# A change to a kernel

A Trainium2 kernel in raw Bass. Each change is traced through the code before it is run; then its result is given, and at the end why.

## The inputs

From the reference program:

~~~python
kernel_name = 'mk_conv_seq_d1_conv_nchw16_5d5294'
~~~

The reference program's inputs, by name, type and shape:

~~~text
x: float32 [16, 16, 197, 768]
L0_conv_down_w: float32 [192, 768]
L0_conv_down_b: float32 [192]
L0_conv_ldw_w: float32 [192, 1, 3, 3]
L0_conv_lpw_w: float32 [192, 192]
L0_conv_lnorm_g: float32 [192]
L0_conv_lnorm_b: float32 [192]
L0_conv_tdw_w: float32 [192, 1, 3]
L0_conv_tpw_w: float32 [192, 192]
L0_conv_tmlp_w1: float32 [384, 192]
L0_conv_tmlp_b1: float32 [384]
L0_conv_tmlp_w2: float32 [192, 384]
L0_conv_tmlp_b2: float32 [192]
L0_conv_tnorm_g: float32 [192]
L0_conv_tnorm_b: float32 [192]
L0_conv_attn_in_w: float32 [576, 192]
L0_conv_attn_in_b: float32 [576]
L0_conv_attn_out_w: float32 [192, 192]
L0_conv_attn_out_b: float32 [192]
L0_conv_aproj_w: float32 [192, 192]
L0_conv_aproj_b: float32 [192]
L0_conv_anorm_g: float32 [192]
L0_conv_anorm_b: float32 [192]
L0_conv_gate_w1: float32 [192, 384]
L0_conv_gate_b1: float32 [192]
L0_conv_gate_w2: float32 [576, 192]
L0_conv_gate_b2: float32 [576]
L0_conv_up_w: float32 [768, 192]
L0_conv_up_b: float32 [768]
L0_conv_cls_w: float32 [768, 192]
L0_conv_cls_b: float32 [768]
~~~

## The kernel

This version passes the check below. Parts that the changes do not touch are left out, as marked.

~~~python
from contextlib import ExitStack
import concourse.bass as bass
from concourse import mybir
F32 = mybir.dt.float32
U32 = mybir.dt.uint32
ACT = mybir.ActivationFunctionType
ALU = mybir.AluOpType
AX = mybir.AxisListType
B, T, SIDE, C, A = 16, 16, 14, 768, 192
HW = SIDE * SIDE
PT = 2 * HW
HA = A // 2
KC = C // 128
PAIRS = T // 2
NPAIR = B * PAIRS
HID = 2 * A
KH = HID // 128
TOPK, HEADS = 8, 4
# ... lines 19 to 49 left out
def after(engine, clip, step):
    steps = CHAIN[engine]
    return clip * len(steps) + (steps.index(step) + 1)
def build(nc, xp, xcls, wdown, w96, wsetup, wcls, w2, aout, v96, v48, v128, consts, out, outcls):
    ds = bass.ds
    with ExitStack() as ctx:
        def sb(name, shape, dt=F32):
            return ctx.enter_context(nc.sbuf_tensor(name, shape, dt))
        def sem(name):
            return ctx.enter_context(nc.semaphore(name))
# ... lines 60 to 66 left out
        VP = sb("VP", [128, KH + 2 * KC])
# ... lines 68 to 86 left out
        NRM = sb("NRM", [HA, 4, PAIRS, PT])
# ... lines 88 to 96 left out
        RY = sb("RY", [HA, 2, PT])
        RT = sb("RT", [HA, 2, PT])
        FT = sb("FT", [HA, 2, PT])
        FU = sb("FU", [HA, 2, 2, PT])
        FS = sb("FS", [HA, 2, B * T])
# ... lines 102 to 105 left out
        G = sb("G", [HA, 2, 2, NANC])
# ... lines 107 to 125 left out
        GG = sb("GG", [HA, 6])
        GB = sb("GB", [HA, 6])
        GC = sb("GC", [HA, 2])
# ... lines 129 to 140 left out
        delta_ready = sem("delta_ready")
# ... lines 142 to 146 left out
        gathered = sem("gathered")
# ... lines 148 to 154 left out
        sq_summed = sem("sq_summed")
        w1_done = sem("w1_done")
# ... lines 157 to 160 left out
        rs_first = sem("rs_first")
        rs_square = sem("rs_square")
        newton_a = sem("newton_a")
# ... lines 164 to 169 stand in the diff
        up_done = sem("up_done")
        resid = sem("resid")
        chain_pe = sem("chain_pe")
        chain_act = sem("chain_act")
        chain_dve = sem("chain_dve")
        cls_loaded = sem("cls_loaded")
# ... lines 176 to 181 left out
        def hold(eng, semaphore, value):
            eng.wait_ge(semaphore, value)
            eng.sem_inc(holds, 1)
# ... lines 185 to 199 left out
        def _(sp):
            for h in range(2):
                sp.sem_inc(stored[h], 16)
            for dst, src in ((WD[:], wdown), (W[:], w96), (XC[0:HA].rearrange("p k n -> p (k n)")[:, 0:NSETUP], wsetup),
                             (W2[:], w2), (AOUT[:], aout), (VA[:], v96), (VH[:], v48), (VP[:], v128),
                             (CST[:], consts)):
                sp.dma_start(dst, src).then_inc(wts_loaded, 16)
            def load_xa(s):
                for h in range(2):
                    sp.wait_ge(xa_used, 2 * s + (h + 1))
                    sp.dma_start(XA[:, HK * h:HK * h + HK, :], xp[s, :, HK * h:HK * h + HK, :]).then_inc(xa_loaded[h], 16)
            def load_xc(k):
                for h in range(2):
                    sp.wait_ge(stored[h], 16 * k + 16)
                    sp.dma_start(XC[:, HK * h:HK * h + HK, :], xp[k, :, HK * h:HK * h + HK, :]).then_inc(xc_loaded[h], 16)
            def store(k):
                for h in range(2):
                    sp.wait_ge(resid, KC * k + (HK * (h + 1) + 2))
                    sp.dma_start(out[k, :, HK * h:HK * h + HK, :], XC[:, HK * h:HK * h + HK, :]).then_inc(stored[h], 16)
            AHEAD = PAIRS + 2
            for s in range(AHEAD):
# ... lines 221 to 233 stand in the diff
                sp.wait_ge(stored[h], 16 * NPAIR + 16)
            sp.dma_start(XC[0:HA].rearrange("p k n -> p (k n)")[:, 0:2 * C], wcls).then_inc(cls_loaded, 16)
            sp.wait_ge(cls_out, KC)
            sp.dma_start(outcls, XA[:].rearrange("p k n -> p (k n)")[:, 0:KC * B * T]).then_inc(cls_stored, 16)
            sp.wait_ge(cls_stored, 16)
        @block.tensor
        def _(pe):
# ... lines 241 to 254 left out
            pe.sem_inc(xa_used, 2)
            for done in (w1_done, w2_done, stats_done):
                pe.sem_inc(done, 1)
            pe.wait_ge(setup_act, 1)
            pe.wait_ge(setup_dve, 7)
            def down_start(s):
                pe.wait_ge(h_ready, KH * s)
            def down_blocks(s, blocks):
# ... lines 263 to 270 left out
            def down(s):
                down_start(s)
                down_blocks(s, range(KC))
            def local(s):
                pe.wait_ge(conv_gelu, 2 * s + 2)
                pe.wait_ge(trans_out, 2 * s + 1)
                for m in range(2):
                    for h in range(2):
                        mm = nc.tensor.matmul(PS[0:HA, 2 + m, 0:PT], LPW[:, h, HA * m:HA * m + HA], GL[:, h, :],
                                              start=(h == 0), stop=(h == 1))
                mm.then_inc(lpw_done, 1)
            def salience(s):
                pe.wait_ge(abs_summed, s + 1)
                pe.wait_ge(newton_a, s)
                nc.tensor.matmul(PS[0:1, 7, 0:PT], ONES[:, 0:1], ADS[:], start=True, stop=True).then_inc(sal_ready, 1)
            def hidden(s, blocks=range(KH), with_a=True):
# ... lines 287 to 291 left out
                for m in blocks:
# ... lines 293 to 295 left out
                    mm.then_inc(w1_done, 1)
            def transition(s):
                pe.wait_ge(local_out, s + 1)
                for k in range(KH):
                    pe.wait_ge(h_ready, KH * s + (KH + k + 1))
                    for m in range(2):
                        mm = nc.tensor.matmul(PS[0:HA, 2 + m, 0:PT], W2[:, k, HA * m:HA * m + HA], H1[:, k, :],
                                              start=(k == 0), stop=(k == KH - 1))
                mm.then_inc(w2_done, 1)
            def stats(s, with_a=True):
                for n in range(2):
                    pe.wait_ge(sq_summed, 2 * s + (n + 2))
                    if n and with_a:
                        pe.wait_ge(topk_step, 5 * s + 10)
                    mm = nc.tensor.matmul(PS[0:HA, 6 + n, 0:PT], ONES[:, 0:HA], SQS[:, n, :], start=True, stop=True)
                mm.then_inc(stats_done, 1)
            def up_block(k, m):
                pe.wait_ge(resid, KC * k + (m + 1))
                for h in range(2):
# ... lines 315 to 326 stand in the diff
                for part in range(2):
                    for hd in range(HEADS):
                        col = part * A + hd * DH
                        for h in range(2):
                            mm = nc.tensor.matmul(PS[0:DH, 4 + part, hd * NANC:(hd + 1) * NANC], AIN[:, h, col:col + DH],
                                                  TOK[:, h, :], start=(h == 0), stop=(h == 1))
                mm.then_inc(chain_pe, 1)
            def values(c):
                pe.wait_ge(chain_dve, after("dve", c, "q"))
# ... lines 336 to 338 left out
            def scores(c):
                pe.wait_ge(chain_dve, after("dve", c, "k"))
# ... lines 341 to 343 left out
            def turn(c):
                pe.wait_ge(chain_act, after("act", c, "v"))
                pe.wait_ge(chain_dve, after("dve", c, "prob"))
# ... lines 347 to 349 left out
            def mix(c):
                pe.wait_ge(chain_dve, after("dve", c, "turned"))
# ... lines 352 to 355 left out
            def attn_out(c):
                pe.wait_ge(chain_dve, after("dve", c, "mixed"))
# ... lines 358 to 362 left out
            def anchors(c):
                pe.wait_ge(chain_dve, after("dve", c, "out"))
# ... lines 365 to 369 left out
            def mean_gate1(c):
                pe.wait_ge(chain_dve, after("dve", c, "ap_scaled"))
# ... lines 372 to 378 left out
            def anchor_var(c):
                pe.wait_ge(chain_act, after("act", c, "square"))
# ... lines 381 to 383 left out
            def gate2(c):
                pe.wait_ge(chain_act, after("act", c, "gelu"))
                for q in range(6):
                    for h in range(2):
# ... lines 388 to 453 stand in the diff
            pe.wait_ge(cls_mean, 1)
            WC = XC[0:HA].rearrange("p k n -> p (k n)")[:, 0:2 * C].rearrange("p (h n) -> p h n", h=2)
            for m in range(KC):
                pe.wait_ge(resid, KC * NPAIR + 2)
                if m >= 2:
                    pe.wait_ge(cls_out, m - 1)
                for h in range(2):
                    mm = nc.tensor.matmul(PS[:, 4 + m % 2, 0:B * T], WC[:, h, 128 * m:128 * m + 128], FS[:, h, :],
# ... lines 462 to 464 left out
        def _(act):
            act.sem_inc(h_ready, KH)
            act.sem_inc(trans_out, 1)
            act.wait_ge(setup_pe, 2)
            act.wait_ge(consts_set, 4)
            nc.scalar.activation(W1P[:], PS[0:HA, 0:2, 0:HID], ACT.Identity).then_inc(setup_act, 1)
# ... lines 471 to 477 stand in the diff
                                         PS[0:HA, h, 0:PT].rearrange("p (f r c) -> p f r c", f=2, c=SIDE),
                                         ACT.Identity, bias=vec("down_b")[:, h:h + 1]).then_inc(ph_ready, 1)
            def take_abs(s, b, j):
                act.wait_ge(delta_ready, 2 * s + 2)
                hold(act, abs_summed, s)
                for h in range(2):
                    nc.scalar.activation(AD[:, h, :], DL[:, h, ds(2 * j + 1, 2), :].rearrange("p f n -> p (f n)"), ACT.Abs,
                                         accum_out=DPS[:, h, b & 1, ds(j, 1)]).then_inc(abs_ready, 1)
            def take_local(s, j):
                act.wait_ge(lpw_done, s + 1)
                hold(act, fused, s + 1)
                nc.scalar.activation(NRM[:, 0:2, j, :], halves(2), ACT.Identity).then_inc(local_out, 1)
# ... lines 490 to 498 stand in the diff
                    nc.scalar.activation(H1[:, m, :], PS[:, (0, 1, 6)[m], 0:PT], ACT.Gelu,
                                         bias=VP[:, m:m + 1]).then_inc(h_ready, 1)
            def take_transition(s, j):
                hold(act, w2_done, s + 2)
                for h in range(2):
                    nc.scalar.activation(NRM[:, 2 + h, j, :], PS[0:HA, 2 + h, 0:PT], ACT.Identity,
                                         bias=vec("mlp_b2")[:, h:h + 1]).then_inc(trans_out, 1)
                act.wait_ge(trans_out, 2 * s + 3)
                hold(act, sq_summed, 2 * s + 2)
                nc.scalar.activation(SQ[:], NRM[:, 2:4, j, :], ACT.Square).then_inc(sq_ready, 1)
            def conv_gelus(s):
                act.wait_ge(conv_taps, 18 * s + 18)
                act.wait_ge(lpw_done, s)
                for h in range(2):
                    nc.scalar.activation(GL[:, h, :].rearrange("p (f r c) -> p f r c", f=2, c=SIDE),
                                         window(CV, h, 0), ACT.Gelu).then_inc(conv_gelu, 1)
# ... lines 515 to 523 stand in the diff
            def attn_exp(c):
                act.wait_ge(chain_dve, after("dve", c, "shifted"))
                nc.scalar.activation(S[:], S[:], ACT.Exp).then_inc(chain_act, 1)
            def anchor_squares(c):
                act.wait_ge(chain_dve, after("dve", c, "centred"))
                nc.scalar.activation(ASQ[:], XCN[:], ACT.Square).then_inc(chain_act, 1)
            def gate_gelu(c):
                act.wait_ge(chain_dve, after("dve", c, "gate1"))
                nc.scalar.activation(GH[:], GH[:], ACT.Gelu).then_inc(chain_act, 1)
            def gate_exp(c):
                act.wait_ge(chain_dve, after("dve", c, "gshift"))
                nc.scalar.activation(GT[:], GT[:], ACT.Exp).then_inc(chain_act, 1)
            def anchor_rsqrt(c):
                act.wait_ge(chain_pe, after("pe", c, "var"))
# ... lines 538 to 602 stand in the diff
                pool.wait_ge(abs_ready, 2 * s + 2)
                pool.wait_ge(sal_ready, s)
                nc.gpsimd.tensor_tensor(ADS[:], AD[:, 0, :], AD[:, 1, :], ALU.add).then_inc(abs_summed, 1)
            def sum_squares(s, n):
                pool.wait_ge(sq_ready, 2 * s + (n + 1))
                pool.wait_ge(stats_done, s + 1)
                nc.gpsimd.tensor_tensor(SQS[:, n, :], SQ[:, 0, :], SQ[:, 1, :], ALU.add).then_inc(sq_summed, 1)
# ... lines 610 to 614 left out
            def gather(s, b, j):
                pool.wait_ge(topk_step, 5 * s + 5)
                for f, frame in tokens(s):
                    for r, token in enumerate(frame):
                        last = nc.gpsimd.tensor_copy(G[:, b & 1, :, ds((2 * j + f) * TOPK + r, 1)],
                                                     PD[:, s & 1, :, ds(token + f * HW, 1)])
                last.then_inc(gathered, 1)
            def scatter(k, j):
                pool.wait_ge(fused, k + (PAIRS + 1))
                for f, frame in tokens(k):
                    for r, token in enumerate(frame):
# ... lines 626 to 654 stand in the diff
        def _(dve):
            v = nc.vector
            dve.sem_inc(newton_a, 1)
            dve.sem_inc(normed, 1)
            dve.sem_inc(fused, PAIRS)
            dve.sem_inc(resid, 2)
            dve.sem_inc(up_done, 2 * KC)
            v.memset(EPSC[:], EPS)
            v.memset(ONES[:], 1.0 / A).then_inc(consts_set, 1)
            dve.wait_ge(consts_set, 4)
            dve.wait_ge(wts_loaded, 16 * (WEIGHT_LOADS - 1))
            v.tensor_reduce(WM[0:HA, 0:2], LPW, AX.X, ALU.add)
            v.tensor_reduce(WM[:, 2:2 + KH], W2[:], AX.X, ALU.add).then_inc(setup_dve, 1)
            dve.wait_ge(setup_dve, 1)
            v.tensor_scalar(WM[:, 2:2 + KH], WM[:, 2:2 + KH], 1.0 / A, None, ALU.mult).then_inc(setup_dve, 1)
            v.tensor_scalar(WM[0:HA, 0:2], WM[0:HA, 0:2], 1.0 / A, None, ALU.mult).then_inc(setup_dve, 1)
# ... lines 671 to 676 left out
            v.tensor_tensor(vec("mlp_b2"), vec("mlp_b2"), PS[0:HA, 2, 0:1].to_broadcast([HA, 2]), ALU.subtract).then_inc(setup_dve, 1)
            def delta(s, b, j):
                dve.wait_ge(ph_ready, 2 * s + 2)
                here = ph_base(j & 1)
                before = here if isinstance(j, int) and j == 0 else ph_base(1 - (j & 1)) + FP
                for f, prev in ((0, before), (1, here)):
                    v.tensor_tensor(DL[:, :, ds(2 * j + 1 + f, 1), :].rearrange("p h f (r c) -> p h (f r) c", c=SIDE),
                                    frame2(PH, here + f * FP), frame2(PH, prev), ALU.subtract).then_inc(delta_ready, 1)
            def anchor_source(s, j):
                dve.wait_ge(gathered, s)
                for f in range(2):
                    dve.wait_ge(delta_ready, 2 * s + (f + 1))
                    v.tensor_tensor(PD[:, s & 1, :, f * HW:(f + 1) * HW].rearrange("p h (r c) -> p h r c", c=SIDE),
# ... lines 690 to 699 stand in the diff
                            tap = v.tensor_scalar(TV[:, h, :], src, TDW[:, h, 0:1], None, ALU.mult)
                        else:
                            dve.wait_ge(tconv_taps, 6 * s + (2 * k + h - 1))
                            tap = v.scalar_tensor_tensor(out=TV[:, h, :], in0=src, scalar=TDW[:, h, k:k + 1],
                                                         in1=TV[:, h, :], op0=ALU.mult, op1=ALU.add)
                        tap.then_inc(tconv_taps, 1)
            def conv_taps_of(s, j, first, last):
                for step in range(first, last):
# ... lines 708 to 710 left out
                    if k == 0:
                        if h == 0:
                            dve.wait_ge(conv_gelu, 2 * s)
                        tap = v.tensor_scalar(dst, src, LDW[:, h, 0:1], None, ALU.mult)
                    else:
                        dve.wait_ge(conv_taps, 18 * s + (step - 1))
                        tap = v.scalar_tensor_tensor(out=dst, in0=src, scalar=LDW[:, h, k:k + 1], in1=dst,
                                                     op0=ALU.mult, op1=ALU.add)
                    tap.then_inc(conv_taps, 1)
            def frame_sums(k):
                dve.wait_ge(scattered, k + 2)
                v.tensor_reduce(FS[:, :, ds(2 * k, 2)], FU[:, k & 1, :, :].rearrange("p h (f n) -> p h f n", f=2), AX.X, ALU.add)
            def residual(k, m):
                dve.wait_ge(up_done, KC * k + (m + 1 + 2 * KC))
                if m % HK == 0:
                    dve.wait_ge(xc_loaded[m // HK], 16 * k + 16)
                v.scalar_tensor_tensor(out=XC[:, m, :], in0=PS[:, 4 + m % 2, 0:PT], scalar=VP[:, KH + m:KH + m + 1],
                                       in1=XC[:, m, :], op0=ALU.add, op1=ALU.add).then_inc(resid, 1)
            def topk(s):
                hold(dve, sal_ready, s + 1)
# ... lines 731 to 733 left out
                for f in range(2):
                    sal = PS[0:1, 7, f * HW:(f + 1) * HW]
                    hold(dve, topk_step, 5 * s + 2)
                    v.max_index(IDN[:, f * TOPK:(f + 1) * TOPK], MX[:, f, :], sal).then_inc(topk_step, 1)
                dve.wait_ge(topk_step, 5 * s + 4)
# ... lines 739 to 766 stand in the diff
            def clip_delta(c):
                link(v.tensor_reduce(GIN[:, 0:2], DPS[:, :, c & 1, :], AX.X, ALU.add), c, "dp")
                link(v.tensor_scalar(GIN[:, 0:2], GIN[:, 0:2], 1.0 / (T * HW), None, ALU.mult), c, "dp_scaled")
                dve.wait_ge(gathered, PAIRS * c + (PAIRS + 1))
                link(v.tensor_copy(TOK[:], G[:, c & 1, :, :]), c, "tok")
            def take_heads(c):
                dve.wait_ge(chain_pe, after("pe", c, "qk"))
                for part, dst, step in ((0, QH, "q"), (1, KHD, "k")):
                    link(v.tensor_tensor(dst[:], PS[0:DH, 4 + part, 0:HEADS * NANC].rearrange("p (h n) -> p h n", h=HEADS),
                                         VH[:, part, :].unsqueeze(2).to_broadcast([DH, HEADS, NANC]), ALU.add), c, step)
            def softmax_top(c):
                dve.wait_ge(chain_pe, after("pe", c, "scores"))
# ... lines 779 to 785 left out
            def softmax_end(c):
                dve.wait_ge(chain_act, after("act", c, "exp"))
# ... lines 788 to 791 left out
            def take_turned(c):
                dve.wait_ge(chain_pe, after("pe", c, "turned"))
                link(v.tensor_copy(ST[:], PS[:, 4, 0:HEADS * NANC].rearrange("p (h n) -> p h n", h=HEADS)), c, "turned")
            def take_mixed(c):
                dve.wait_ge(chain_pe, after("pe", c, "mixed"))
                link(v.tensor_tensor(OH[:], PS[0:DH, 5, 0:HEADS * NANC].rearrange("p (h n) -> p h n", h=HEADS),
                                     VH[:, 2, :].unsqueeze(2).to_broadcast([DH, HEADS, NANC]), ALU.add), c, "mixed")
            def take_projected(c, bank, dst, bias, step):
                dve.wait_ge(chain_pe, after("pe", c, step))
# ... lines 801 to 806 left out
            def centre(c):
                dve.wait_ge(chain_pe, after("pe", c, "mean_gate1"))
                link(v.tensor_tensor(XCN[:], A2[:], PS[0:HA, 4, 0:NANC].unsqueeze(1).to_broadcast([HA, 2, NANC]),
                                     ALU.subtract), c, "centred")
                link(v.tensor_tensor(GH[:], vec("gate_b1"), PS[0:HA, 4, 256:258], ALU.add), c, "gate1")
            three = [HA, 3, 2]
            g3 = GT[:].rearrange("p (g h) -> p g h", h=2)
            def gates_top(c):
                dve.wait_ge(chain_pe, after("pe", c, "gate2"))
                link(v.tensor_tensor(GT[:], vec("gate_b2"), PS[0:HA, 4, 300:306], ALU.add), c, "gate2")
                link(v.tensor_tensor(GM[:], GT[:, 0:2], GT[:, 2:4], ALU.max), c, "gmax1")
                link(v.tensor_tensor(GM[:], GM[:], GT[:, 4:6], ALU.max), c, "gmax2")
                link(v.tensor_tensor(g3, g3, GM[:].unsqueeze(1).to_broadcast(three), ALU.subtract), c, "gshift")
            def gates_end(c):
                dve.wait_ge(chain_act, after("act", c, "gate_exp"))
# ... lines 822 to 827 left out
                link(v.tensor_tensor(GC[:], GB[:, 0:2], GB[:, 2:4], ALU.add), c, "const1")
                link(v.tensor_tensor(GC[:], GC[:], GB[:, 4:6], ALU.add), c, "const2")
            def anchor_norm(c):
                dve.wait_ge(chain_act, after("act", c, "rsqrt_sq"))
                link(v.scalar_tensor_tensor(out=AT[:], in0=PS[0:HA, 5, 0:NANC], scalar=EPSC[:], in1=AT[:],
                                            op0=ALU.add, op1=ALU.mult), c, "newton1")
                link(v.tensor_scalar(AT[:], AT[:], -0.5, 1.5, ALU.mult, ALU.add), c, "newton2")
                link(v.tensor_tensor(AY[:], AY[:], AT[:], ALU.mult), c, "newton3")
# ... lines 836 to 918 stand in the diff
            for m in range(KC):
                dve.wait_ge(cls_mm, m + 1)
                v.scalar_tensor_tensor(out=XK[:, m, :], in0=PS[:, 4 + m % 2, 0:B * T],
                                       scalar=VP[:, KH + KC + m:KH + KC + m + 1], in1=XK[:, m, :],
                                       op0=ALU.add, op1=ALU.add).then_inc(cls_out, 1)
# ... lines 924 to 967 left out
~~~

## The check

Each version is built for the chip and then run in the instruction-level simulator with its race detector on. The run must end, and the outputs must be finite and agree with the reference within bounds. A version can fail by a data race, a semaphore race, a deadlock, NaN or inf, wrong values, a read of memory that it has not written, or a refusal by the build. The simulator fills memory that was never written with NaN and refuses most reads of bytes that still belong to an earlier tile. The race detector takes semaphore waits and drains, with what follows from them, as order. Queue order serves between TensorE's matmuls and transposes, except in the row-tile case below; on another engine it does not order a compute instruction's write after an earlier compute instruction's read, whatever the distance. It also counts as data races, when nothing orders them, two engines on one PSUM bank and 32-partition quadrant, reads included; two matmuls from different row tiles of one tiling mode into one bank and quadrant; and two Pool instructions in which different Q7 cores both read or both write the same 16 partitions, the cores being counted from each operand's start partition. A wait on an engine's compute instruction covers its earlier compute instructions. Most reads of SBUF or PSUM bytes last written under another tensor's name are refused, padding included.

## Change 1, to the kernel above

~~~diff
--- before.py
+++ after.py
@@ -164,6 +164,7 @@
         newton_b = sem("newton_b")
         newton_c = sem("newton_c")
         normed = sem("normed")
+        normed_trans = sem("normed_trans")
         weighted = sem("weighted")
         fused = sem("fused")
         scattered = sem("scattered")
@@ -221,13 +222,15 @@
                 load_xa(s)
                 if s == 1:
                     sp.wait_ge(setup_pe, 2)
+                    load_xc(0)
             with sp.Fori(0, NPAIR - AHEAD) as k:
-                load_xc(k)
                 load_xa(k + AHEAD)
                 store(k)
-            with sp.Fori(NPAIR - AHEAD, NPAIR) as k:
-                load_xc(k)
+                load_xc(k + 1)
+            with sp.Fori(NPAIR - AHEAD, NPAIR - 1) as k:
                 store(k)
+                load_xc(k + 1)
+            store(NPAIR - 1)
             sp.wait_ge(xa_used, 2 * NPAIR + 2)
             sp.dma_start(XA[:].rearrange("p k n -> p (k n)")[:, 0:KC * B * T], xcls).then_inc(cls_loaded, 16)
             for h in range(2):
@@ -315,12 +318,17 @@
                     mm = nc.tensor.matmul(PS[:, 4 + m % 2, 0:PT], UP[:, h, 128 * m:128 * m + 128],
                                           FU[:, k & 1, h, :], start=(h == 0), stop=(h == 1))
                 mm.then_inc(up_done, 1)
-            def up(k, s=None):
+            def up(k):
                 pe.wait_ge(scattered, k + 2)
                 for m in range(KC):
                     up_block(k, m)
-                    if s is not None and m == 1:
-                        salience(s)
+            def up_after_chain(k, c):
+                pe.wait_ge(scattered, k + 2)
+                for m, step in ((0, "gate2"), (1, "newton1")):
+                    pe.wait_ge(chain_dve, after("dve", c, step))
+                    up_block(k, m)
+                for m in range(2, KC):
+                    up_block(k, m)
             def heads(c):
                 pe.wait_ge(resid, KC * PAIRS * c + 2)
                 pe.wait_ge(chain_dve, after("dve", c, "tok"))
@@ -388,66 +396,81 @@
                         mm = nc.tensor.matmul(PS[0:HA, 4, 300 + q:301 + q], GW2[:, h, HA * q:HA * q + HA], GH[:, h:h + 1],
                                               start=(h == 0), stop=(h == 1))
                 mm.then_inc(chain_pe, 1)
-            down(0)
-            salience(0)
-            down(1)
-            local(0)
-            salience(1)
-            hidden(0)
-            transition(0)
-            with pe.Fori(2, PAIRS) as j:
-                down(j)
-                stats(j - 2)
-                local(j - 1)
-                salience(j)
-                hidden(j - 1)
-                transition(j - 1)
-            with pe.Fori(1, B) as b:
+            def upper_half(s):
+                local(s - 1)
+                hidden(s - 1, (0,))
+                salience(s)
+                hidden(s - 1, (1, 2))
+                transition(s - 1)
+            def first_pair(b):
                 s, c = b * PAIRS, b - 1
+                down_start(s)
+                down_blocks(s, (0, 1, 2))
                 heads(c)
-                down_start(s)
-                down_blocks(s, (0, 1))
+                down_blocks(s, (3,))
                 values(c)
                 scores(c)
-                down_blocks(s, (2, 3, 4, 5))
+                down_blocks(s, (4, 5))
                 turn(c)
                 stats(s - 2)
                 mix(c)
                 local(s - 1)
                 attn_out(c)
-                salience(s)
                 hidden(s - 1, (0,))
                 anchors(c)
+                salience(s)
                 hidden(s - 1, (1, 2))
                 mean_gate1(c)
                 transition(s - 1)
                 anchor_var(c)
                 gate2(c)
+            def other_pairs(b):
                 with pe.Fori(1, PAIRS) as j:
                     s = b * PAIRS + j
-                    down(s)
+                    k = s - (PAIRS + 1)
+                    down_start(s)
+                    down_blocks(s, (0, 1))
+                    pe.wait_ge(scattered, k + 2)
+                    for m in range(4):
+                        up_block(k, m)
+                        if m < 3:
+                            down_blocks(s, (m + 2,))
                     stats(s - 2)
-                    local(s - 1)
-                    up(s - (PAIRS + 1), s)
-                    hidden(s - 1)
-                    transition(s - 1)
-                up(b * PAIRS - 1)
-            s, c = NPAIR - 1, B - 1
+                    down_blocks(s, (5,))
+                    up_block(k, 4)
+                    up_block(k, 5)
+                    upper_half(s)
+            down(0)
+            salience(0)
+            down(1)
+            upper_half(1)
+            with pe.Fori(2, PAIRS) as j:
+                down(j)
+                stats(j - 2)
+                upper_half(j)
+            first_pair(1)
+            with pe.Fori(2, B) as b:
+                other_pairs(b - 1)
+                first_pair(b)
+                up_after_chain((b - 1) * PAIRS - 1, b - 1)
+            other_pairs(B - 1)
+            s, c = NPAIR, B - 1
             heads(c)
             values(c)
             scores(c)
-            stats(s - 1, False)
-            local(s)
+            stats(s - 2, False)
             turn(c)
+            local(s - 1)
             mix(c)
-            hidden(s, (0, 1, 2), False)
+            hidden(s - 1, (0, 1, 2), False)
             attn_out(c)
-            transition(s)
+            transition(s - 1)
             anchors(c)
             mean_gate1(c)
-            stats(s, False)
+            stats(s - 1, False)
             anchor_var(c)
             gate2(c)
+            up_after_chain(s - PAIRS - 1, c)
             with pe.Fori(NPAIR - PAIRS, NPAIR) as k:
                 up(k)
             pe.wait_ge(cls_loaded, 32)
@@ -471,7 +494,6 @@
             act.wait_ge(setup_dve, 7)
             def take_ph(s, j):
                 act.wait_ge(xa_used, 2 * s + 4)
-                act.wait_ge(gathered, s)
                 hold(act, delta_ready, 2 * s)
                 for h in range(2):
                     nc.scalar.activation(window(PH, h, ph_base(j & 1)),
@@ -490,9 +512,10 @@
                 act.wait_ge(local_out, s + 1)
                 hold(act, sq_summed, 2 * s + 1)
                 nc.scalar.activation(SQ[:], NRM[:, 0:2, j, :], ACT.Square).then_inc(sq_ready, 1)
-            def gelus(s):
+            def tconv_gelu_of(s):
                 act.wait_ge(tconv_taps, 6 * s + 6)
                 nc.scalar.activation(TV[:], TV[:], ACT.Gelu).then_inc(tconv_gelu, 1)
+            def hidden_gelus(s):
                 act.wait_ge(w2_done, s + 1)
                 for m in range(KH):
                     act.wait_ge(w1_done, KH * s + (m + 2))
@@ -515,9 +538,15 @@
             def rsqrts(s):
                 act.wait_ge(stats_done, s + 2)
                 act.wait_ge(normed, s + 1)
+                act.wait_ge(normed_trans, s + 1)
                 nc.scalar.activation(RY[:], halves(6), ACT.Abs_reciprocal_sqrt, bias=EPSC[:]).then_inc(rs_first, 1)
                 act.wait_ge(rs_first, s + 1)
                 nc.scalar.activation(RT[:], RY[:], ACT.Square).then_inc(rs_square, 1)
+            def weigh(k, j):
+                hold(act, fused, k + PAIRS)
+                for h in range(2):
+                    nc.scalar.activation(FT[:, h, :], NRM[:, 2 + h, j, :], ACT.Identity, bias=GC[:, h:h + 1],
+                                         scale=GG[:, 2 + h:3 + h]).then_inc(weighted, 1)
             def take_values(c):
                 act.wait_ge(chain_pe, after("pe", c, "v"))
                 nc.scalar.activation(VV[:], PS[:, 4, 0:A], ACT.Identity).then_inc(chain_act, 1)
@@ -538,65 +567,72 @@
                 nc.scalar.activation(AY[:], PS[0:HA, 5, 0:NANC], ACT.Abs_reciprocal_sqrt, bias=EPSC[:]).then_inc(chain_act, 1)
                 act.wait_ge(chain_act, after("act", c, "rsqrt"))
                 nc.scalar.activation(AT[:], AY[:], ACT.Square).then_inc(chain_act, 1)
-            take_ph(0, 0)
-            take_abs(0, 0, 0)
-            conv_gelus(0)
-            take_ph(1, 1)
-            take_abs(1, 0, 1)
-            take_local(0, 0)
-            gelus(0)
-            take_transition(0, 0)
-            conv_gelus(1)
-            with act.Fori(2, PAIRS) as j:
-                take_ph(j, j)
-                rsqrts(j - 2)
-                take_abs(j, 0, j)
-                take_local(j - 1, j - 1)
-                gelus(j - 1)
-                take_transition(j - 1, j - 1)
-                conv_gelus(j)
-            with act.Fori(1, B) as b:
+            def first_pair(b):
                 s, c = b * PAIRS, b - 1
                 take_values(c)
                 attn_exp(c)
                 take_ph(s, 0)
                 rsqrts(s - 2)
+                conv_gelus(s - 1)
                 take_abs(s, b, 0)
+                tconv_gelu_of(s - 1)
                 take_local(s - 1, PAIRS - 1)
-                gelus(s - 1)
+                hidden_gelus(s - 1)
                 anchor_squares(c)
                 gate_gelu(c)
                 take_transition(s - 1, PAIRS - 1)
-                conv_gelus(s)
                 gate_exp(c)
                 anchor_rsqrt(c)
+                act.wait_ge(chain_dve, after("dve", c, "const2"))
+                weigh(s - PAIRS, 0)
+            def pair(s, b, j):
+                take_ph(s, j)
+                conv_gelus(s - 1)
+                take_abs(s, b, j)
+                tconv_gelu_of(s - 1)
+                take_local(s - 1, j - 1)
+                hidden_gelus(s - 1)
+                take_transition(s - 1, j - 1)
+            def other_pairs(b):
                 with act.Fori(1, PAIRS) as j:
                     s = b * PAIRS + j
-                    take_ph(s, j)
+                    weigh(s - PAIRS, j)
                     rsqrts(s - 2)
-                    take_abs(s, b, j)
-                    take_local(s - 1, j - 1)
-                    gelus(s - 1)
-                    take_transition(s - 1, j - 1)
-                    conv_gelus(s)
-            s, c = NPAIR - 1, B - 1
+                    pair(s, b, j)
+            take_ph(0, 0)
+            take_abs(0, 0, 0)
+            pair(1, 0, 1)
+            with act.Fori(2, PAIRS) as j:
+                rsqrts(j - 2)
+                pair(j, 0, j)
+            first_pair(1)
+            with act.Fori(2, B) as b:
+                other_pairs(b - 1)
+                first_pair(b)
+            other_pairs(B - 1)
+            s, c = NPAIR, B - 1
             take_values(c)
             attn_exp(c)
-            rsqrts(s - 1)
-            take_local(s, PAIRS - 1)
-            gelus(s)
-            take_transition(s, PAIRS - 1)
+            rsqrts(s - 2)
+            conv_gelus(s - 1)
+            tconv_gelu_of(s - 1)
+            take_local(s - 1, PAIRS - 1)
+            hidden_gelus(s - 1)
+            take_transition(s - 1, PAIRS - 1)
             anchor_squares(c)
             gate_gelu(c)
-            rsqrts(s)
+            rsqrts(s - 1)
             gate_exp(c)
             anchor_rsqrt(c)
+            act.wait_ge(chain_dve, after("dve", c, "const2"))
+            with act.Fori(0, PAIRS) as j:
+                weigh(NPAIR - PAIRS + j, j)
         @block.gpsimd
         def _(pool):
             pool.memset(PH[:], 0.0).then_inc(consts_set, 1)
             pool.memset(DL[:, :, 0, :], 0.0).then_inc(consts_set, 1)
             pool.memset(DL[:, :, T + 1, :], 0.0).then_inc(consts_set, 1)
-            for done in (gathered, sq_summed, scattered):
+            for done in (gathered, sq_summed, scattered, normed_trans):
                 pool.sem_inc(done, 1)
             pool.wait_ge(consts_set, 4)
             def sum_abs(s):
@@ -626,29 +662,48 @@
                         at = FU[:, k & 1, :, ds(token + f * HW, 1)]
                         last = nc.gpsimd.tensor_tensor(at, at, Z[:, :, ds((2 * j + f) * TOPK + r, 1)], ALU.add)
                 last.then_inc(scattered, 1)
-            sum_abs(0)
-            gather(0, 0, 0)
-            with pool.Fori(1, PAIRS) as j:
-                sum_abs(j)
-                sum_squares(j - 1, 0)
-                gather(j, 0, j)
-                sum_squares(j - 1, 1)
-            with pool.Fori(1, B) as b:
+            def norm_transition(s, j):
+                hold(pool, newton_c, s + 1)
+                at = NRM[:, 2:4, j, :]
+                nc.gpsimd.tensor_tensor(at, at, RY[:, 1:2, :].to_broadcast([HA, 2, PT]), ALU.mult).then_inc(normed_trans, 1)
+            def first_pair(b):
                 s = b * PAIRS
                 sum_abs(s)
                 sum_squares(s - 1, 0)
+                norm_transition(s - 2, PAIRS - 2)
                 gather(s, b, 0)
                 sum_squares(s - 1, 1)
                 scatter(s - PAIRS, 0)
+            def other_pairs(b):
                 with pool.Fori(1, PAIRS) as j:
                     s = b * PAIRS + j
+                    scatter(s - PAIRS, j)
                     sum_abs(s)
                     sum_squares(s - 1, 0)
+                    norm_transition(s - 2, (j + (PAIRS - 2)) & (PAIRS - 1))
                     gather(s, b, j)
                     sum_squares(s - 1, 1)
-                    scatter(s - PAIRS, j)
+            sum_abs(0)
+            gather(0, 0, 0)
+            sum_abs(1)
+            sum_squares(0, 0)
+            gather(1, 0, 1)
+            sum_squares(0, 1)
+            with pool.Fori(2, PAIRS) as j:
+                sum_abs(j)
+                sum_squares(j - 1, 0)
+                norm_transition(j - 2, j - 2)
+                gather(j, 0, j)
+                sum_squares(j - 1, 1)
+            first_pair(1)
+            with pool.Fori(2, B) as b:
+                other_pairs(b - 1)
+                first_pair(b)
+            other_pairs(B - 1)
             sum_squares(NPAIR - 1, 0)
+            norm_transition(NPAIR - 2, PAIRS - 2)
             sum_squares(NPAIR - 1, 1)
+            norm_transition(NPAIR - 1, PAIRS - 1)
             with pool.Fori(0, PAIRS) as j:
                 scatter(NPAIR - PAIRS + j, j)
         @block.vector
@@ -690,10 +745,13 @@
                                     frame2(PH, ph_base(j & 1) + f * FP),
                                     DL[:, :, ds(2 * j + 1 + f, 1), :].rearrange("p h f (r c) -> p h (f r) c", c=SIDE),
                                     ALU.add).then_inc(ph_delta, 1)
-            def tconv(s, j, with_a=True):
-                dve.wait_ge(w1_done, KH * s + 1)
-                dve.wait_ge(delta_ready, 2 * s + (4 if with_a else 2))
-                for k in range(3):
+            def tconv(s, j, taps, with_a=True):
+                for k in taps:
+                    if k == 0:
+                        dve.wait_ge(w1_done, KH * s + 1)
+                        dve.wait_ge(delta_ready, 2 * s + 2)
+                    if k == 2 and with_a:
+                        dve.wait_ge(delta_ready, 2 * s + 4)
                     for h in range(2):
                         src = DL[:, h, ds(2 * j + k, 2), :].rearrange("p f n -> p (f n)")
                         if k == 0:
@@ -739,28 +797,23 @@
                 v.tensor_copy(IDX[0:1, s & (2 * PAIRS - 1), :], IDN[:]).then_inc(topk_step, 1)
             def fuse(k, j):
                 dve.wait_ge(up_done, KC * k + KC)
-                dve.wait_ge(fused, k + PAIRS)
-                for h in range(2):
-                    v.tensor_scalar(FT[:, h, :], NRM[:, 2 + h, j, :], GG[:, 2 + h:3 + h], GC[:, h:h + 1],
-                                    ALU.mult, ALU.add).then_inc(weighted, 1)
                 for h in range(2):
                     dve.wait_ge(weighted, 2 * k + (h + 1))
                     last = v.scalar_tensor_tensor(out=FU[:, k & 1, h, :], in0=NRM[:, h, j, :], scalar=GG[:, h:h + 1],
                                                   in1=FT[:, h, :], op0=ALU.mult, op1=ALU.add)
                 last.then_inc(fused, 1)
-            def finalize(s, j):
+            def newton_start(s):
                 dve.wait_ge(rs_square, s + 1)
                 v.scalar_tensor_tensor(out=RT[:], in0=halves(6), scalar=EPSC[:], in1=RT[:],
                                        op0=ALU.add, op1=ALU.mult).then_inc(newton_a, 1)
+            def newton_end(s, j):
                 dve.wait_ge(newton_a, s + 2)
                 v.tensor_scalar(RT[:], RT[:], -0.5, 1.5, ALU.mult, ALU.add).then_inc(newton_b, 1)
                 dve.wait_ge(newton_b, s + 1)
                 v.tensor_tensor(RY[:], RY[:], RT[:], ALU.mult).then_inc(newton_c, 1)
                 dve.wait_ge(newton_c, s + 1)
-                for n in range(2):
-                    last = v.tensor_tensor(NRM[:, 2 * n:2 * n + 2, j, :], NRM[:, 2 * n:2 * n + 2, j, :],
-                                           RY[:, n:n + 1, :].to_broadcast([HA, 2, PT]), ALU.mult)
-                last.then_inc(normed, 1)
+                at = NRM[:, 0:2, j, :]
+                v.tensor_tensor(at, at, RY[:, 0:1, :].to_broadcast([HA, 2, PT]), ALU.mult).then_inc(normed, 1)
             def link(instruction, c, step):
                 instruction.then_inc(chain_dve, 1)
                 dve.wait_ge(chain_dve, after("dve", c, step))
@@ -836,83 +889,112 @@
                 dve.wait_ge(scattered, PAIRS * c + 1)
                 link(v.tensor_tensor(Z[:], XCN[:], AY[:].unsqueeze(1).to_broadcast([HA, 2, NANC]), ALU.mult), c, "znorm")
                 link(v.tensor_tensor(Z[:], Z[:], GG[:, 4:6].unsqueeze(2).to_broadcast([HA, 2, NANC]), ALU.mult), c, "z")
-            def front(s, b, j):
-                delta(s, b, j)
-                anchor_source(s, j)
-            def finish(k):
-                frame_sums(k)
-                for m in range(KC):
-                    residual(k, m)
-            front(0, 0, 0)
-            topk(0)
-            conv_taps_of(0, 0, 0, 18)
-            front(1, 0, 1)
-            tconv(0, 0)
-            topk(1)
-            conv_taps_of(1, 1, 0, 18)
-            with dve.Fori(2, PAIRS) as j:
-                front(j, 0, j)
-                tconv(j - 1, j - 1)
-                finalize(j - 2, j - 2)
-                topk(j)
-                conv_taps_of(j, j, 0, 18)
-            with dve.Fori(1, B) as b:
+            def first_pair(b, with_up):
                 s, c = b * PAIRS, b - 1
+                conv_taps_of(s - 1, 1, 0, 7)
                 clip_delta(c)
                 take_heads(c)
+                conv_taps_of(s - 1, 1, 7, 9)
                 softmax_top(c)
+                conv_taps_of(s - 1, 1, 9, 11)
                 softmax_end(c)
+                conv_taps_of(s - 1, 1, 11, 13)
                 take_turned(c)
-                front(s, b, 0)
+                conv_taps_of(s - 1, 1, 13, 16)
                 take_mixed(c)
-                tconv(s - 1, PAIRS - 1)
+                conv_taps_of(s - 1, 1, 16, 18)
                 take_projected(c, 4, A1, "out_b", "out")
-                finalize(s - 2, PAIRS - 2)
+                tconv(s - 1, PAIRS - 1, (0, 1))
+                newton_start(s - 2)
+                delta(s, b, 0)
+                tconv(s - 1, PAIRS - 1, (2,))
                 take_anchors(c)
+                anchor_source(s, 0)
+                centre(c)
+                newton_end(s - 2, PAIRS - 2)
+                gates_top(c)
                 topk(s)
-                centre(c)
-                conv_taps_of(s, 0, 0, 8)
-                gates_top(c)
-                conv_taps_of(s, 0, 8, 18)
                 gates_end(c)
                 anchor_norm(c)
                 fuse(s - PAIRS, 0)
+                if with_up:
+                    for m in range(KC):
+                        residual(s - PAIRS - 1, m)
+                    frame_sums(s - PAIRS - 1)
+            def other_pairs(b):
                 with dve.Fori(1, PAIRS) as j:
                     s = b * PAIRS + j
                     k = s - (PAIRS + 1)
-                    front(s, b, j)
-                    tconv(s - 1, j - 1)
-                    finalize(s - 2, (j + (PAIRS - 2)) & (PAIRS - 1))
+                    fuse(s - PAIRS, j)
+                    conv_taps_of(s - 1, j - 1, 0, 5)
+                    for m in range(4):
+                        residual(k, m)
+                        conv_taps_of(s - 1, j - 1, 4 * m + 5, min(4 * m + 9, 18))
+                    newton_start(s - 2)
+                    tconv(s - 1, j - 1, (0, 1))
+                    delta(s, b, j)
+                    tconv(s - 1, j - 1, (2,))
+                    residual(k, 4)
+                    residual(k, 5)
+                    anchor_source(s, j)
                     frame_sums(k)
-                    for m in range(KC):
-                        residual(k, m)
-                        conv_taps_of(s, j, m, m + 1)
-                        if m == 3:
-                            topk(s)
-                    conv_taps_of(s, j, KC, 18)
-                    fuse(s - PAIRS, j)
-                finish(b * PAIRS - 1)
-            s, c = NPAIR - 1, B - 1
+                    newton_end(s - 2, (j + (PAIRS - 2)) & (PAIRS - 1))
+                    topk(s)
+            delta(0, 0, 0)
+            anchor_source(0, 0)
+            topk(0)
+            conv_taps_of(0, 0, 0, 18)
+            tconv(0, 0, (0, 1))
+            delta(1, 0, 1)
+            tconv(0, 0, (2,))
+            anchor_source(1, 1)
+            topk(1)
+            with dve.Fori(2, PAIRS) as j:
+                conv_taps_of(j - 1, j - 1, 0, 18)
+                tconv(j - 1, j - 1, (0, 1))
+                newton_start(j - 2)
+                delta(j, 0, j)
+                tconv(j - 1, j - 1, (2,))
+                anchor_source(j, j)
+                newton_end(j - 2, j - 2)
+                topk(j)
+            first_pair(1, False)
+            with dve.Fori(2, B) as b:
+                other_pairs(b - 1)
+                first_pair(b, True)
+            other_pairs(B - 1)
+            s, c = NPAIR, B - 1
             clip_delta(c)
             take_heads(c)
             softmax_top(c)
             softmax_end(c)
-            finalize(s - 1, PAIRS - 2)
+            newton_start(s - 2)
             take_turned(c)
-            tconv(s, PAIRS - 1, False)
+            conv_taps_of(s - 1, 1, 0, 18)
+            tconv(s - 1, PAIRS - 1, (0, 1, 2), False)
             take_mixed(c)
+            newton_end(s - 2, PAIRS - 2)
             take_projected(c, 4, A1, "out_b", "out")
             take_anchors(c)
             centre(c)
-            finalize(s, PAIRS - 1)
+            newton_start(s - 1)
+            newton_end(s - 1, PAIRS - 1)
             gates_top(c)
             gates_end(c)
             anchor_norm(c)
             fuse(NPAIR - PAIRS, 0)
+            for m in range(KC):
+                residual(NPAIR - PAIRS - 1, m)
+            frame_sums(NPAIR - PAIRS - 1)
             with dve.Fori(1, PAIRS) as j:
-                fuse(NPAIR - PAIRS + j, j)
-                finish(NPAIR - PAIRS - 1 + j)
-            finish(NPAIR - 1)
+                k = NPAIR - PAIRS + j
+                fuse(k, j)
+                for m in range(KC):
+                    residual(k - 1, m)
+                frame_sums(k - 1)
+            for m in range(KC):
+                residual(NPAIR - 1, m)
+            frame_sums(NPAIR - 1)
             v.tensor_scalar(FS[:], FS[:], 1.0 / HW, None, ALU.mult).then_inc(cls_mean, 1)
             XK = XA[:].rearrange("p k n -> p (k n)")[:, 0:KC * B * T].rearrange("p (k n) -> p k n", k=KC)
             dve.wait_ge(cls_loaded, 32)
~~~

### Trace

1. Hunks, in order.
- New semaphore `normed_trans`.
- SP: `load_xc(0)` moves into the `s == 1` branch, and later loads follow `store(k)`. Touches XC, `stored`, `xc_loaded`.
- PE: `up` loses its salience argument; `up_after_chain` is added, on banks 4 and 5 with `chain_dve` waits.
- PE schedule: `upper_half`, `first_pair` and `other_pairs`. Downs and ups interleave, and salience sits between hidden blocks.
- ACT: `take_ph` loses its `gathered` wait and `gelus` is split. `rsqrts` waits `normed_trans`, and `weigh` now writes FT.
- ACT schedule: `conv_gelus` trails by one pair, and weigh comes first in `other_pairs`.
- Pool: `norm_transition` scales NRM[:, 2:4], and the order is changed.
- DVE: `tconv` takes a tap list and `fuse` no longer writes FT. `finalize` is split, and `normed` covers NRM[:, 0:2] only.
- DVE schedule: residual now precedes `frame_sums`, and `finish` is gone. FU, FS, `resid`, `up_done`, `weighted` and `fused` are involved.

2. SP. XC is refilled under `sp.wait_ge(stored[h], 16 * k + 16)`. For k=0 the initial 16 meets it. For k=1 it needs 32, which `store(0)` gives. At k=117 the last `load_xa` is 127, then `store(117)` and `load_xc(118)`. The second loop runs 118 to 126 and loads up to 127; `store(127)` closes. Every index appears once. The setup weights in XC are guarded by `sp.wait_ge(setup_pe, 2)`; their readers are in lines left out, so nothing is concluded about them. `load_xa(k+10)` needs `down(k+9)`. On PE that pair's downs are interleaved with `up_block(k, m)`, whose XC data was requested one trip earlier. No cycle.

3. `take_ph(s)` without `gathered`: does anything still read the PH half being overwritten? That half holds pair s-2. `hold(act, delta_ready, 2 * s)` means delta(s-1) has completed, and a wait on a DVE instruction covers the earlier ones. Printed order puts anchor_source(s-2) and conv_taps_of(s-2) before delta(s-1). The `delta_ready` hold closes it.

4. `weigh` reads NRM[:, 2:4], which Pool now scales. `normed_trans` starts at 1. In `first_pair`, `rsqrts(s-2)` waits for s-1, so norms up to s-3 are done; in `other_pairs` the one before weigh is `rsqrts(s-3)`, so norms up to s-4 are done; both are far past k = s-8. In the tail, `rsqrts(127)` waits 128, covering norm 126. What about weigh(127, 7)? It holds fused ≥ 135, that is fuse(126). Before it, DVE ran frame_sums(120), which waits scattered ≥ 122. Scatter(120) comes after norm_transition(127) on Pool. Ordered. FT overwrites are guarded by `hold(act, fused, k + PAIRS)`, since fuse(k-1) was the reader.

5. Banks 6 and 7. salience(s) waits `newton_a` ≥ s, which newton_start(s-2) meets (initial 1 plus s-1 increments), so the statistics in bank 7 have been read. hidden block 2 writes bank 6 after that wait in `upper_half`. stats(s-2) on bank 6 follows `down_start`'s h_ready ≥ 3s, so the gelu of block 2 has been read. Bank 7 in stats waits topk_step ≥ 5s, that is topk(s-1). These hold.

6. Steady-trip liveness at s=17 (k=8). DVE's fuse(9) needs up_done ≥ 60 = 12 + 48, ups 0..7. PE issued those in `other_pairs(1)` and `up_after_chain(7, 1)`. The chain waits there are "gate2" and "newton1", and DVE issues both before its residuals. The residuals of 8 need FU[0] fused and scattered, and Pool ends `first_pair(2)` with scatter(8, 0). newton_start(15) needs stats(15), which PE reaches after up_block(8, 3); its resid ≥ 52 is met by residual(8, 1). No cycle appears.

7. FU reuse. FU[:, k & 1] is written by fuse(k), then modified by scatter(k), and read by PE `up(k)` and by DVE `frame_sums(k)`. The latter is `v.tensor_reduce(FS..., FU[:, k & 1, ...], AX.X, ALU.add)` with no increment. What orders fuse(k+2) after that read? In fuse, `dve.wait_ge(up_done, KC * k + KC)` covers the PE readers. For the DVE read, the old `finish` ran frame_sums(k) first and the residuals after it. up_block(k, 5) waits resid ≥ 6k+6, and with two initial counts this needs residual(k, 3). So up_done for pair k carried order from a DVE instruction later than frame_sums(k). Now frame_sums follows all residuals, so that path is lost.

8. In `other_pairs` the replacement is newton_end: `dve.wait_ge(newton_b, s + 1)` waits on a DVE instruction issued after frame_sums(k), and the next trip's fuse comes later. That case closes.

9. In `first_pair(b, True)` the residuals and `frame_sums(s - PAIRS - 1)` are the last lines. Take b=2, s=16: frame_sums(7) reads FU[1]. The next code is `other_pairs(2)`, j=1, s=17, which starts with `fuse(s - PAIRS, j)` = fuse(9, 1), writing FU[1]. Its waits:
- up_done ≥ 60. Ups 0..7 are done; the newest DVE event behind them is residual(7, 3), before frame_sums(7).
- weighted ≥ 19, from ACT weigh(9, 1), which holds fused ≥ 17, that is fuse(8), issued before residual(7, 0). ACT's work just before that waits on "const2", older still.

No DVE instruction after frame_sums(7) increments anything before fuse(9), and no drain is printed. The read and the write are on one DVE queue, which the check does not accept as order for a write after a read.

10. The tail has the same shape. frame_sums(119) reads FU[1]; trip j=1 then issues fuse(121), writing FU[1], behind up_done ≥ 732 (ups 0..119) and weighted ≥ 243 (after fuse(120)). Neither follows frame_sums(119). Each later trip, such as frame_sums(120) then fuse(122), repeats it.

11. Remaining places. `weigh` passes scale and bias as [HA, 1] slices, legal on ScalarE. norm_transition touches SBUF only, so the Pool rule on PSUM is respected. Its RY read is protected from the next rsqrts by `act.wait_ge(normed_trans, s + 1)`. Final hidden and stats guards lie partly in lines left out.

12. Weighing. The loads, the pool normalisation, the banks and the liveness close on printed lines. The FU write after frame_sums has no order on any schedule, first for pair 7 against fuse(9). Values would likely stay right, so the race detector should be what stops the version. Forecast: a data race on FU between DVE's frame_sums read and the following fuse write.

Verdict before the run: it fails with a data race (chance of passing: 5 in 100).

### Result

The version deadlocked.

~~~text
DeadlockException: Deadlock detected!
simulate(): machine quiescent with 7 timeline(s) still parked — deadlock:
  Core 0: PE waits for DVE, DVE waits for PE.
  The program has branches, so an instruction said to be still to come may never run.
  Core 0: PE is stuck at I-8721 (FusedRegOps, just before kernel.py:339): resid (Sem145) is 44 and must be >= 50. DVE I-7098 (TensorScalarPtr, kernel.py:785) adds 1 on each pass of its loop, and DVE is stuck in that loop at I-7534; 35 more instructions would add to it.
  Core 0: DVE is stuck at I-7534 (TensorTensor, kernel.py:828): chain_pe (Sem146) is 10 and must be >= 11. PE I-720 (Matmult, kernel.py:339) would add 1, but comes 16 instructions after I-8721, where PE is stuck; 19 more instructions would add to it.
  Core 0: SP is stuck at I-8690 (FusedRegOps, just before kernel.py:211): xa_used (Sem112) is 35 and must be >= 36. PE I-577 (Matmult, kernel.py:270) adds 1 on each pass of its loop, and PE is stuck in that loop at I-8721; 5 more instructions would add to it.
  Core 0: PL is stuck at I-4433 (EventSemaphore, just before kernel.py:641): abs_ready (Sem116) is 32 and must be >= 34. ACT I-1644 (Activation, kernel.py:506) adds 1 on each pass of its loop, and ACT is stuck in that loop at I-1734; 5 more instructions would add to it.
  Core 0: ACT is stuck at I-1734 (Activation, kernel.py:552): chain_pe (Sem146) is 10 and must be >= 12. PE I-720 (Matmult, kernel.py:339) would add 1, but comes 16 instructions after I-8721, where PE is stuck; 19 more instructions would add to it.
~~~

## Trying a fix

PE is parked in `heads(1)`: `KC * PAIRS * c + 2` is 50, while `resid` is 44, its initial 2 plus residuals 0 to 6. The change moved residual(7) behind the chain, and DVE waits for "qk" (`chain_pe` 10 of 11), which `heads(1)` alone can send. SP, Pool and ACT starve behind PE. Banks 4 and 5 need only residuals through 8c-1-1 read, and DVE issues those before "tok", which `heads` already awaits; dropping the `resid` wait also avoids a negative count at c=0. Behind the deadlock lie steps 9 and 10: `frame_sums` after the residuals leaves FU's reuse unordered. At the end the FS scaling likewise follows frame_sums(127) with no wait. Sums must precede residuals at these three places; `newton_end` covers `other_pairs`.

~~~diff
--- before.py
+++ after.py
@@ -331,5 +331,4 @@
                     up_block(k, m)
             def heads(c):
-                pe.wait_ge(resid, KC * PAIRS * c + 2)
                 pe.wait_ge(chain_dve, after("dve", c, "tok"))
                 for part in range(2):
@@ -919,7 +918,7 @@
                 fuse(s - PAIRS, 0)
                 if with_up:
+                    frame_sums(s - PAIRS - 1)
                     for m in range(KC):
                         residual(s - PAIRS - 1, m)
-                    frame_sums(s - PAIRS - 1)
             def other_pairs(b):
                 with dve.Fori(1, PAIRS) as j:
@@ -984,16 +983,16 @@
             anchor_norm(c)
             fuse(NPAIR - PAIRS, 0)
+            frame_sums(NPAIR - PAIRS - 1)
             for m in range(KC):
                 residual(NPAIR - PAIRS - 1, m)
-            frame_sums(NPAIR - PAIRS - 1)
             with dve.Fori(1, PAIRS) as j:
                 k = NPAIR - PAIRS + j
                 fuse(k, j)
+                frame_sums(k - 1)
                 for m in range(KC):
                     residual(k - 1, m)
-                frame_sums(k - 1)
+            frame_sums(NPAIR - 1)
             for m in range(KC):
                 residual(NPAIR - 1, m)
-            frame_sums(NPAIR - 1)
             v.tensor_scalar(FS[:], FS[:], 1.0 / HW, None, ALU.mult).then_inc(cls_mean, 1)
             XK = XA[:].rearrange("p k n -> p (k n)")[:, 0:KC * B * T].rearrange("p (k n) -> p k n", k=KC)
~~~

The "tok" wait covers every earlier bank reader, and up_block(7, 0) asks for only 43. DVE then reaches residual(7, 0) after fuse(8), whose `up_done` count of 54 is met by pairs 0 to 6. With the sums first, fuse(9) follows frame_sums(7) through residual(7, 3) and up_block(7, 5), and the FS scaling is ordered the same way. frame_sums(7) needs only scatter(7), already done. Left-out guards in `hidden` and the tail remain the main risk. Chance of passing: 80 in 100.

The patched version passed the check.

The run confirms that the stop is gone and that no race is left in the simulator; the patched version was not run on a chip. This cures the deadlock that the run reported, and it closes the order gaps, which no run reported. It gives up residuals before `frame_sums` where it swaps them, and keeps that order in `other_pairs`. No run tested a swap alone. The "three places" come to four swaps in the patch, since step 10 covers two. "must precede" is too strong, since a wait on a count raised by `frame_sums` would also serve.

## Why change 1 failed

A wait has to be satisfiable by work that the partner engine can reach without an increment that comes after the wait. `up(b * PAIRS - 1)` and `finish(b * PAIRS - 1)` used to end the body before the next `heads`. The change moved that pair's ups and residuals behind the chain that `heads` starts, and left the count in `heads` as it was. A chip would hang on the same unsatisfiable waits. By the check's rule, DVE's queue alone orders no write after an earlier read.

The trace in hindsight. Step 6 went wrong. It examined liveness at s = 17 and took `up_after_chain(7, 1)` as already issued, concluding "No cycle appears". No step ran `first_pair(2)` through `heads(1)`. Step 2's picture of downs interleaved with `up_block(k, m)` fits `other_pairs` only: at k = 7, `load_xa(17)` needs the downs of pair 16, and three of their blocks stand behind `heads(1)`. Step 12 repeated the error when it said that the liveness closes on printed lines, and it ranked the race first, though execution never reached `fuse(9)`.

The order gap in steps 7, 9 and 10 does follow from the printed code and the stated check, though no run showed it. The patched version lacks it, because the old path through a later residual, `resid` and `up_done` is back.

The trace also missed the final scaling of FS, which in the failing version follows `frame_sums(NPAIR - 1)` with no wait. The Trainium skill's VectorE page gives measurements of stale same-engine reads after writes without a semaphore, so step 12's "Values would likely stay right" was unfounded for that pair.

To carry over. When work is moved behind a chain of waits between two engines, recount each unchanged wait on the semaphore that work increments, at the first trip where it runs late. Here that is `resid` in `heads(1)`, before any race further on is ranked first.
